# A change to a kernel

A Trainium2 kernel in raw Bass. Each change is traced through the code before it is run; then its result is given, and at the end why.

## The inputs

The reference program's inputs, by name, type and shape:

~~~text
x: float32 [2, 2048, 512]
ctx_1024: float32 [2, 128, 512]
L0_xattn_Wq: float32 [512, 512]
L0_xattn_bq: float32 [512]
L0_xattn_Wk: float32 [512, 512]
L0_xattn_bk: float32 [512]
L0_xattn_Wv: float32 [512, 512]
L0_xattn_bv: float32 [512]
L0_xattn_Wo: float32 [512, 512]
L0_xattn_bo: float32 [512]
L0_ffn_router_w: float32 [16, 512]
L0_ffn_correction_bias: float32 [16]
L0_ffn_gate_w: float32 [16, 512, 128]
L0_ffn_up_w: float32 [16, 512, 128]
L0_ffn_down_w: float32 [16, 128, 512]
L0_ffn_shared_gate_w: float32 [1024, 512]
L0_ffn_shared_up_w: float32 [1024, 512]
L0_ffn_shared_down_w: float32 [512, 1024]
~~~

## The kernel

This version passes the check below. Parts that the changes do not touch are left out, as marked.

~~~python
from contextlib import ExitStack
import numpy as np
import concourse.bass as bass
from concourse import mybir
F32 = mybir.dt.float32
F16 = mybir.dt.float16
ALU = mybir.AluOpType
ACT = mybir.ActivationFunctionType
AX_X = mybir.AxisListType.X
P = 128
B, L, D = 2, 2048, 512
M = 128
TOP_K = int(2 * np.log(L))
E, H = 16, 128
GROUPS, PER_GROUP, TOP_GROUPS, TOP_E = 4, 4, 2, 4
HS = 1024
SH = HS // H
KC = D // P
S = B * L
T = S // P
TB = 4
NB = S // (P * TB)
BLK = P * TB
NA = L // P
PTW = M + L + M
EARLY = L - BLK
STEPS = (((0, L // 2), (L // 2, EARLY)), ((0, EARLY),))
EPS = 1e-5
WS = 64.0
NP = S * TOP_E
BLOCKS = (NP + E * (P - 1)) // P
COLUMNS = BLOCKS + BLOCKS % 2
UNROLLED = 8
LOOPED = BLOCKS // UNROLLED - 1
WITH = 2
FIRST = 5
SPLIT = E // (FIRST - WITH)
HALF = NB // B
ORDER = (0, 2, 1, 3)
TURN_AT = (0, 2, 1, 3)
CW = 16
ATTEND = {1: 2, 3: 3, 5: 4, 7: 5, 9: 6, 11: 7}
NORM = {0: 1, **{g + 2: n for g, n in ATTEND.items()}}
THIRD_AHEAD = (3, 5)
ROUTE = {2: 1, **{g + 4: n for g, n in ATTEND.items()}}
CONVERT = {15: 1, **{g: 1 for g in range(17, 24)}, **{g: 1 for g in (25, 26, 28, 29, 31, 32, 35, 37)}}
PLACES = 22
HOT = {26: (0, 3), 27: (3, 6), 28: (6, 9), 29: (9, 11), 30: (11, 14), 31: (14, 17), 32: (17, 19), 33: (19, 22), 34: (22, 25),
       35: (25, 27), 36: (27, 30), 37: (30, 32)}
LAST = range(FIRST * SH, S // BLK * SH)
OLD = (6, 7, 7)
OUT_AT, IN_AT, QUARTER_AT = (10, 16, 22, 28), (36, 42, 48, 54), (60, 68, 76, 84)
OLD_IN = {-1: (0, 1), 0: (2, 3), 1: (4, 5), 2: (6, 7), 7: (8, 9), 9: (10, 11), 11: (12, 13), 12: (14, 15), 16: (16, 17), 18: (18, 19)}
X1_IN = {4: (24, 25), 5: (26, 27), 13: (28, 29), 14: (30, 31)}
TURN_IN = (3, 6, 8, 10)
PARTS_AT = (0, 4, *(6,) * 6, 4, *(6,) * 4, 4, 6, 6, 4, *(6,) * 6, 4)
RING = 4
SUM_AT = {(0, 0, 10): 1, (0, 0, 11): 2, **{(0, 1, n): i + 3 for i, n in enumerate((0, 1, 3, 4, 6, 7, 9, 10))},
          (1, 0, 11): 0, **{(1, 1, n): n + 11 for n in range(NA - 11)}}
WEIGHTS = {1: (3, 4), 2: (5,), 4: (6,), 5: (7,)}
WARM = 4
ID_MID = S / 2.0
ROUND = 12582912.0
GONE = -3.0e38
C_ID, C_ONES, C_J0, C_J1, C_IS, C_T = 0, 128, 132, 260, 388, 516
C_END = C_T + NA * P
R_EXP, R_BLK, R_TRI = 0, E, E + COLUMNS
R_END = R_TRI + P
def constants():
    c = np.zeros((P, C_END), np.float32)
    eye = np.eye(P, dtype=np.float32)
    c[:, C_ID:C_ID + P] = eye
    c[:, C_ONES:C_ONES + 4] = [1, 1, 1, -1]
    c[0, C_J0] = 1
    c[:, C_J1:C_J1 + P][1:, 1:] = eye[1:, 1:][::-1]
    scale = 1.0 / (4 * D)
    c[:, C_IS:C_IS + P] = eye * scale
    d = np.arange(L)
    hilbert = np.zeros(L)
    hilbert[1::2] = -2.0 / L / np.tan(np.pi * d[1::2] / L)
    q, p = np.arange(P)[:, None], np.arange(P)[None, :]
    for a in range(NA):
        c[:, C_T + a * P:C_T + (a + 1) * P] = scale * hilbert[(P * a + p - q) % L]
    r = np.zeros((P, R_END), np.float32)
    r[:, R_EXP:R_EXP + E] = np.arange(E)
    r[:, R_BLK:R_BLK + COLUMNS] = np.arange(COLUMNS)
    r[:, R_TRI:R_TRI + P] = q < p
    return c, r
class Links:
    def __init__(self, engine, semaphore):
        self.engine, self.semaphore, self.count = engine, semaphore, 0
    def start(self, instruction):
        self.count += 1
        instruction.then_inc(self.semaphore, 1)
    def wait(self):
        self.engine.wait_ge(self.semaphore, self.count)
    def done(self, instruction):
        self.start(instruction)
        self.wait()
def build(nc, x, ctxT, wk, wqT, wv, wo, biases, bo, cb, routerT, gu_w, dn_w, const, const_r, out):
    with ExitStack() as ctx:
        def sem(name):
            return ctx.enter_context(nc.semaphore(name))
        KB = 1024
        R1, R2, R3 = 48 * KB, 96 * KB, 65280
        arena = ctx.enter_context(nc.sbuf_tensor("arena", [P, (R1 + R2 + R3) // 4], F32))
        def view(offset, shape, dt=F32):
            n = int(np.prod(shape))
            v = arena[:, offset // 4:(offset + n * (2 if dt == F16 else 4)) // 4]
            if dt != F32:
                v = v.bitcast(dt)
            if len(shape) == 2:
                v = v.rearrange("p (a b) -> p a b", a=shape[0])
            elif len(shape) == 3:
                v = v.rearrange("p (a b c) -> p a b c", a=shape[0], b=shape[1])
            return v
        wk_sb, wq_sb = view(0, [KC, D]), view(8 * KB, [KC, D])
        wv_sb, wo_sb = view(16 * KB, [KC, D]), view(24 * KB, [KC, D])
        ctx_sb = view(32 * KB, [KC, B * M])
        kT, vT = view(36 * KB, [KC, B * M]), view(40 * KB, [KC, B * M])
        xn_b0 = view(0, [TB, D])
        gu_hi_s, gu_lo_s = view(0, [SH, 2 * D], F16), view(16 * KB, [SH, 2 * D], F16)
        dn_hi_s, dn_lo_s = view(32 * KB, [SH, D], F16), view(40 * KB, [SH, D], F16)
        o = R1
        x_sb = view(o, [T, D])
        xnT = [view(o + 64 * KB, [KC, BLK]), view(o + 72 * KB, [KC, BLK])]
        skew_c = [view(o + 80 * KB, [L]), view(o + 88 * KB, [L])]
        skew_d = [view(o + 88 * KB, [L]), view(24 * KB, [L])]
        xtb_c = view(o + 80 * KB, [2, 2 * KC, BLK], F16)
        gu_hi_r, gu_lo_r = view(o, [E, 2 * D], F16), view(o + 32 * KB, [E, 2 * D], F16)
        dn_hi_r, dn_lo_r = view(o + 64 * KB, [E, D], F16), view(o + 80 * KB, [E, D], F16)
        o1 = R1 + R2
        vo = view(o1 + 10368, [B, 2, D], F16)
        st = [view(o1 + 14464, [2, BLK], F16), view(o1 + 16512, [2, BLK], F16)]
        s_silu, s_h = view(o1, [BLK]), view(o1 + 2 * KB, [BLK])
        s_hb = view(o1 + 4 * KB, [2, 2, BLK], F16)
        zeros = view(o1, [BLK])
        scores = view(o1 + 8 * KB, [T * E])
        xtb_p = arena[:, (o1 + 10368) // 4:(o1 + 10368 + 32 * KB) // 4].bitcast(F16).rearrange(
            "p (j r) -> p j r", j=2)[:, :, 0:2 * KC * BLK].rearrange("p j (n q) -> p j n q", n=2 * KC)
        o2 = o1 + 18560
        pt = [view(o2, [PTW]), view(o1, [PTW])]
        c_sb, c_t = view(o2 + 9216, [C_T]), view(o2 + 16 * KB, [NA * P])
        hi16 = [view(o2, [TB, D], F16), view(o2 + 32 * KB, [TB, D], F16)]
        lo16 = [view(o2 + 4 * KB, [TB, D], F16), view(o + 76 * KB, [TB, D], F16)]
        biased, tmp, cnt, slot = (view(o2 + 2 * KB * i, [T * E]) for i in range(4))
        before_tile, so_far_b = view(o2, [(T + 1) * E], F16), view(o2 + 6 * KB, [T * E], F16)
        so_far = before_tile[:, E:]
# ... lines 149 to 164 left out
        top8_e = view(o + 91 * KB, [T, 8])
        picked = [view(o + 92 * KB + KB * i, [T * E], F16) for i in range(TOP_E)]
        hot_row = [view(o2 + KB * i, [TOP_E, P], F16) for i in range(4)]
        hot_blk = [view(o2 + 4 * KB + 2 * COLUMNS * TOP_E * i, [TOP_E, COLUMNS], F16) for i in range(3)]
        hot_blk.append(view(o1 + 8 * KB, [TOP_E, COLUMNS], F16))
        xgT = view(o3, [2, 2 * KC, P], F16)
        xd = [xg[:, 3, :], view(o1 + 4 * KB, [2 * D], F16)]
# ... lines 172 to 174 left out
        r_hb, r_hT = view(o3 + 10 * KB, [2, 2, H], F16), view(o3 + 11 * KB, [2, 2, P], F16)
        ybuf = [view(o + 8 * KB * r, [TOP_E, D]) for r in range(RING)]
        old = [view(o + 8 * KB * (RING + k), [TB, D]) for k in range(FIRST)]
        xt_end = view(o + 88 * KB, [2 * KC, BLK], F16)
        x1_end = {FIRST: x1b, **{k: view(o + 8 * KB * (RING + k - 1), [TB, D]) for k in range(FIRST + 1, NB)}}
        o4 = o3 + 12 * KB
        small = view(o4, [(R1 + R2 + R3 - o4) // 4])
        at = [0]
        def little(n, dt=F32):
            words = n if dt != F16 else (n + 1) // 2
            v = small[:, at[0]:at[0] + words]
            at[0] += words
            assert at[0] <= (R1 + R2 + R3 - o4) // 4
            return v if dt == F32 else v.bitcast(dt)
# ... lines 189 to 223 left out
        weights16 = little(2 * P, F16).rearrange("p (v n) -> p v n", v=2)
        places16 = little(COLUMNS, F16)
        token_id = little(T)
        token_now = little(8, I32)
        load_e, nblk, first_a, first_b, last_blk = (early[:, E * i:E * i + E] for i in range(5))
        bank = [ctx.enter_context(nc.psum_tensor(f"bank{i}", [P, 512], F32)) for i in range(8)]
        bank16 = [bk[:, :].bitcast(F16) for bk in bank]
        pt_dram = nc.dram_tensor("pt_dram", [B, P, PTW], F32)
        g_dram = nc.dram_tensor("g_dram", [B, 2, M + L], F16)
        xr_dram = nc.dram_tensor("xr_dram", [S, 2 * D], F16)
        x1_dram = nc.dram_tensor("x1_dram", [S, D], F32)
        x1s_dram = nc.dram_tensor("x1s_dram", [FIRST, P, TB, D], F32)
        y_dram = nc.dram_tensor("y_dram", [BLOCKS * P, D], F32)
        x_rows = x.rearrange("(q t p) d -> q p t d", t=TB, p=P)
        xr_rows = xr_dram.rearrange("(q t p) d -> q p t d", t=TB, p=P)
        x1_rows = x1_dram.rearrange("(q t p) d -> q p t d", t=TB, p=P)
        out_rows = out.rearrange("(q t p) d -> q p t d", t=TB, p=P)
        out_tiles = out.rearrange("(t p) d -> t p d", p=P)
        y_tiles = y_dram.rearrange("(n p) d -> n p d", p=P)
        def only(v, i, *rest):
            v = v[(slice(None), bass.ds(i, 1)) + rest]
            names = "abcd"[:len(v.shape) - 1]
            if len(v.shape) == 3:
                return v.rearrange("p a b -> p (a b)")
            return v.rearrange("p a b c -> p (a b) c")
        def item(d, i):
            d = d[bass.ds(i, 1)]
            if len(d.shape) == 3:
                return d.rearrange("a p n -> (a p) n")
            return d.rearrange("a p t n -> (a p) t n")
        def skewed(b, start, pitch, first, end):
            return bass.AP(pt_dram, b * P * PTW + start + first, [[pitch, P], [1, end - first]])
        s_const, s_tables, s_kw2 = sem("identity_in"), sem("tables_in"), sem("wk_in_2")
        s_kw, s_qw, s_vw, s_ow = (sem(n) for n in ("wk_in", "wq_in", "wv_in", "wo_in"))
        s_x = [sem(f"x_in{q}") for q in range(NB)]
        s_misc = sem("router_in")
        s_mm, s_mm_sb = sem("projection_done"), sem("projection_saved")
        s_var, s_std, s_xn = sem("var_ready"), sem("std_ready"), sem("xn_ready")
        s_nmr, s_xna = sem("shift_ready"), sem("xn_ready_by_act")
        s_tp, s_tp_sb = sem("transposed"), sem("transposes_saved")
        s_pt, s_pt_sb = sem("pt_done"), sem("pt_saved")
        s_ptw = [sem(f"pt_written{b}") for b in range(B)]
        s_pte = sem("pt_early_written")
        s_sk, s_sk2 = ([sem(f"skew_{part}_in{b}") for b in range(B)] for part in ("early", "late"))
        s_u, s_u_sb = sem("sums_done"), sem("sums_saved")
        s_ev, s_ev_sb = sem("even_done"), sem("even_saved")
        s_mT, s_mT_sb = sem("mean_done"), sem("mean_saved")
        s_cand, s_cand_in = sem("candidates_ready"), sem("candidates_in")
        s_best, s_exp = sem("best_ready"), sem("exp_done")
        s_list, s_list_in, s_tile_exp = sem("chosen_ready_by_tile"), sem("chosen_in_by_tile"), sem("tile_exp_done")
        s_total, s_inv = sem("total_spread"), sem("total_inverted")
        s_g, s_gw = sem("g_ready"), sem("g_written")
        s_xbo, s_warm, s_vo = sem("x_plus_bo"), sem("zeros_ready"), sem("vo_low_ready")
        s_st = [sem("circulant_in0"), sem("circulant_in1")]
        s_at, s_x1, s_bn = sem("attention_done"), sem("x1_ready"), sem("bn_stats_done")
        s_mv, s_rstd = sem("moments_ready"), sem("rstd_ready")
        s_xn0, s_hi0, s_lo0 = sem("block0_xn2_ready"), sem("block0_hi_ready"), sem("block0_lo_ready")
        s_var2, s_std2, s_xn2 = sem("var2_ready"), sem("std2_ready"), sem("xn2_ready")
        s_hi, s_lo = sem("xn2_hi_ready"), sem("xn2_lo_ready")
        s_tp2 = sem("xn2_turned")
        s_lg, s_lgs, s_lgl = sem("logits_done"), sem("logits_saved"), sem("low_logits_saved")
        s_x1w = sem("x1_written")
        s_xrw = [sem("xr_written0"), sem("xr_written1")]
        s_stage = [sem(f"stage_in{i}") for i in range(4)]
        s_stage_r = [sem("routed_stage_in0"), sem("routed_stage_in1")]
        s_whi, s_wlo = sem("shared_w_hi"), sem("shared_w_lo")
        s_wrd_r = sem("routed_w_read")
        s_whi_r, s_wlo_r = sem("routed_w_hi"), sem("routed_w_lo")
        s_rt = sem("router_split")
        s_sig, s_chosen, s_rank = sem("scores_ready"), sem("chosen_ready"), sem("ranks_done")
        s_sofar = sem("chosen_so_far_ready")
        s_expert, s_picked = sem("block_experts_ready"), sem("picked_used")
        s_hot, s_hot_used, s_tok = sem("one_hot_ready"), sem("one_hot_used"), sem("tokens_ready")
        s_token_now = sem("tokens_copied")
        s_ids = sem("token_ids_ready")
        s_dve = sem("dve_step")
        s_xt, s_x1i = sem("xt_in"), sem("x1_in")
        s_r0, s_r0a, s_r0d = sem("rows0_turned"), sem("rows0_saved_by_act"), sem("rows0_saved_by_dve")
        s_xq = {k: sem(f"xt_quarters_in{k}") for k in (FIRST + 1, FIRST + 2)}
        s_sg, s_su, s_ss, s_sh32 = sem("shared_gate"), sem("shared_up"), sem("shared_silu"), sem("shared_h32")
        s_shh, s_shl, s_sd = sem("shared_h_hi"), sem("shared_h_lo"), sem("shared_down")
        s_x1s, s_x1sw = sem("x1s_ready"), sem("x1s_written")
        s_xg = [sem(f"rows_gathered{r}") for r in range(3)]
        s_xd, s_dt = ([sem(f"fourth_rows_{n}{h}") for h in range(2)] for n in ("gathered", "turned"))
        s_tx, s_txe = sem("rows_turned"), sem("turned_rows_saved")
        s_rg, s_rs, s_rh = sem("routed_gate_up"), sem("routed_silu"), sem("routed_h32")
        s_ht, s_hte = sem("routed_h_turned"), sem("routed_h_turned_saved")
        s_rhh, s_rhl = sem("routed_h_hi"), sem("routed_h_lo")
        s_rd, s_ye = sem("routed_down"), sem("y_saved")
        s_yw = [sem(f"y_written{r}") for r in range(4)]
        s_yg = [sem(f"y_gathered{r}") for r in range(RING)]
        s_old = [sem(f"x1s_in{k}") for k in range(FIRST)]
        s_x1e = [sem(f"x1_in_late{k}") for k in range(NB - FIRST - 1)]
        s_ylast = [sem(f"last_y_gathered{e}") for e in range(TOP_E)]
        s_cmb = sem("result_added")
        s_fin = sem("last_down_done")
        s_out = sem("out_written")
        turns = []
        for k, olds in enumerate(OLD):
            turns += [(FIRST + k, (FIRST + k) * TB + t) for t in range(TB)]
            turns += [(FIRST + k, m) for m in range(sum(OLD[:k]), sum(OLD[:k + 1]))]
        of_block = [[n for n, (k, m) in enumerate(turns) if k == FIRST + b] for b in range(len(OLD))]
        def result(m):
            return old[m // TB][:, m % TB, :] if m < FIRST * TB else x1_end[m // TB][:, m % TB, :]
        block = ctx.enter_context(nc.Block())
        PARTS = ((0, 0), (0, 1), (1, 0))
        GATE_UP = ((0, 1), (6, 7))
        BANKS_FREE = (2, 0, 3, 1)
        FIRST_G = (3, 4, 5, 6)
        def stage_of(n):
            return n % 2 if n < TB else 2 + n % 2
        def on_tensor(s):
            return 3 * (s // 4) + s % 4
        def gate_up_bank(s, n):
            return bank[(6 if isinstance(s, int) and s < 2 else 2) + n % 2]
        def written(r):
            return 16 * len(range(r, BLOCKS, 4))
        def settled(engine):
            engine.wait_ge(s_const, 16)
        @block.sync
        def _(sp):
            def x_in(q):
                sp.dma_start(x_sb[:, TB * q:TB * q + TB, :], x_rows[q]).then_inc(s_x[q], 16)
            sp.dma_start(ctx_sb, ctxT).then_inc(s_kw, 16)
            sp.dma_start(wk_sb[:, 0:KC // 2, :], wk[:, 0:KC // 2, :]).then_inc(s_kw, 16)
            sp.dma_start(wk_sb[:, KC // 2:KC, :], wk[:, KC // 2:KC, :]).then_inc(s_kw2, 16)
            sp.dma_start(bias_sb, biases).then_inc(s_kw2, 16)
            x_in(0)
            sp.dma_start(wq_sb, wqT).then_inc(s_qw, 16)
            sp.dma_start(c_sb[:, 0:C_J0], const[:, 0:C_J0]).then_inc(s_const, 16)
            for q in range(1, HALF):
                x_in(q)
            sp.dma_start(c_sb[:, C_J0:C_T], const[:, C_J0:C_T]).then_inc(s_tables, 16)
            sp.dma_start(c_t, const[:, C_T:C_END]).then_inc(s_tables, 16)
            x_in(HALF)
            sp.dma_start(bo_sb, bo).then_inc(s_misc, 16)
            sp.dma_start(rt32, routerT).then_inc(s_misc, 16)
            sp.dma_start(cb_sb, cb).then_inc(s_misc, 16)
            sp.dma_start(cr_sb, const_r).then_inc(s_misc, 16)
            x_in(HALF + 1)
            sp.dma_start(wv_sb, wv).then_inc(s_vw, 16)
            def skew_early(n):
                lo, hi = STEPS[0][n]
                sp.wait_ge(s_pt_sb, hi // BLK)
                sp.dma_start(pt_dram[0][:, M + lo:M + hi], pt[0][:, M + lo:M + hi]).then_inc(s_ptw[0], 16)
                sp.wait_ge(s_ptw[0], 16 * (n + 1))
                sp.dma_start(skew_c[0][:, max(lo - M, 0):hi - M], skewed(0, 2 * M - 1, PTW - 1, max(lo - M, 0), hi - M)
                             ).then_inc(s_sk[0], 16)
                sp.dma_start(skew_d[0][:, max(lo, M):hi], skewed(0, 1, PTW + 1, max(lo, M), hi)).then_inc(s_sk[0], 16)
            def skew_late(b):
                sp.wait_ge(s_pt_sb, 4 * (b + 1))
                sp.dma_start(pt_dram[b][:, M + EARLY:PTW], pt[b][:, M + EARLY:PTW]).then_inc(s_ptw[b], 16)
                sp.dma_start(pt_dram[b][:, 0:M], pt[b][:, 0:M]).then_inc(s_ptw[b], 16)
                sp.wait_ge(s_ptw[b], 16 * (2 if b else len(STEPS[0]) + 2))
                sp.dma_start(skew_c[b][:, EARLY - M:L], skewed(b, 2 * M - 1, PTW - 1, EARLY - M, L)).then_inc(s_sk2[b], 16)
                sp.dma_start(skew_d[b][:, EARLY:L], skewed(b, 1, PTW + 1, EARLY, L)).then_inc(s_sk2[b], 16)
                sp.dma_start(skew_d[b][:, 0:M], skewed(b, 1, PTW + 1, 0, M)).then_inc(s_sk2[b], 16)
            def candidates_in(b):
                sp.wait_ge(s_cand, b + 1)
                sp.dma_start(row_c[b][0:1, :].rearrange("o (a n) -> o a n", n=CW), cand[0:NA, :]).then_inc(s_cand_in, 16)
            def chosen_in(b):
                sp.wait_ge(s_list, b + 1)
                sp.dma_start(chosen_l[0:NA, :], row_l[b][0:1, :].rearrange("o (a n) -> o a n", n=CW + 1)
                             ).then_inc(s_list_in, 16)
            def delays(b):
                sp.wait_ge(s_g, b + 1)
                sp.dma_start(g_dram[b, :, M:M + L].rearrange("v (a p) -> a v p", p=P), weights16[0:NA]).then_inc(s_gw, 16)
                sp.dma_start(g_dram[b:b + 1, :, 0:M], weights16[NA - 1:NA]).then_inc(s_gw, 16)
                sp.wait_ge(s_gw, 32 * (b + 1))
            def circulant(k, j):
                at = (k // HALF) * 2 * (M + L) + k % HALF * BLK + 1
                sp.dma_start(st[j], bass.AP(g_dram, at, [[1, P], [M + L, 2], [1, BLK]])).then_inc(s_st[j], 16)
            def x1_out(k):
                sp.wait_ge(s_x1, TB * (k + 1))
                sp.dma_start(x1_rows[k], x_sb[:, k * TB:k * TB + TB, :]).then_inc(s_x1w, 16)
            def second_norm_out(k, j):
                sp.wait_ge(*((s_hi, k) if k else (s_hi0, TB)))
                sp.dma_start(xr_rows[k][:, :, 0:D], hi16[j]).then_inc(s_xrw[j], 16)
                sp.wait_ge(*((s_lo, k) if k else (s_lo0, TB)))
                sp.dma_start(xr_rows[k][:, :, D:2 * D], lo16[j]).then_inc(s_xrw[j], 16)
            def next_circulant(k):
                sp.wait_ge(s_at, TB * (k - 1))
                circulant(k, k % 2)
            def turned(k, dst):
                sp.wait_ge(s_xrw[k % 2], 32 * (k // 2 + 1))
                return sp.dma_start_transpose(dst, xr_dram[k * BLK:(k + 1) * BLK, :])
            def for_router(k):
                sp.wait_ge(s_lg, k)
                turned(k, router_rows).then_inc(s_tp2, 16)
            def turned_in(k, dst):
                if k > 1:
                    sp.wait_ge(s_xt, 16 * (k - 1))
                turned(k, dst).then_inc(s_xt, 16)
            def x1_in(k):
                sp.dma_start(x1b, x1_rows[k]).then_inc(s_x1i, 16)
            def x1s_out(k):
                sp.wait_ge(s_x1s, TB * (k + 1))
                sp.dma_start(x1s_dram[k], x1b).then_inc(s_x1sw, 16)
            def routed_weights(n, j):
                if not isinstance(n, int) or n >= 2:
                    sp.wait_ge(s_wlo_r, n - 1)
                sp.dma_start(stage_r[j][:, 0:2 * D], item3(gu_w, SH + n)).then_inc(s_stage_r[j], 16)
                sp.dma_start(stage_r[j][:, 2 * D:3 * D], item3(dn_w, SH + n)).then_inc(s_stage_r[j], 16)
            def item3(d, i):
                return d[bass.ds(i, 1)].rearrange("a p n -> (a p) n")
# ... lines 429 to 487 left out
            def later_turned_in(k):
                turned_in(k, xtb_p[:, (k - WITH) % 2, :, :])
            def next_x1_in(k):
                sp.wait_ge(s_x1sw, 16 * (k + 1))
                x1_in(k + 1)
# ... lines 493 to 499 left out
            def y_out(s, r):
                sp.wait_ge(s_ye, s + 1)
                sp.dma_start(item(y_tiles, s), y_sb[r]).then_inc(s_yw[r], 16)
            def turn_fourth(g, h):
                settled(sp)
                sp.wait_ge(s_xd[h], 16 * (g // 2 + 1))
                if g >= 2:
                    sp.wait_ge(s_rg, 4 * g - 4)
                sp.dma_start_transpose(xdT[h], xd[h]).then_inc(s_dt[h], 16)
            def x1s_tile_out(k, t):
                sp.wait_ge(s_x1s, TB * k + BANKS_FREE.index(t) + 1)
                sp.dma_start(x1s_dram[k][:, t, :], x1b[:, t, :]).then_inc(s_x1sw, 16)
            def x1_tile_in(k, t):
                sp.dma_start(x1b[:, t, :], x1_rows[k][:, t, :]).then_inc(s_x1i, 16)
            def quarter_turned_in(k, dst, t):
                sp.dma_start_transpose(dst[:, :, t * P:t * P + P], xr_dram[(k * TB + t) * P:(k * TB + t + 1) * P, :]
                                       ).then_inc(s_xq[k], 16)
# ... lines 517 to 534 left out
            def old_in(k, t):
                sp.dma_start(old[k][:, t, :], x1s_dram[k][:, t, :]).then_inc(s_old[k], 16)
            def x1_late_in(k, t):
                sp.dma_start(x1_end[k][:, t, :], x1_rows[k][:, t, :]).then_inc(s_x1e[k - FIRST - 1], 16)
            def result_out(m):
                sp.dma_start(out_tiles[m], result(m)).then_inc(s_out, 16)
            def own_out(k):
                for t in range(TB):
                    sp.wait_ge(s_x1s, TB * k + t + 1)
                    result_out(k * TB + t)
# ... lines 545 to 551 left out
            loads(-1)
            for n, (k, m) in enumerate(turns):
                sp.wait_ge(s_cmb, TOP_E * (n + 1))
                if m < FIRST * TB:
                    result_out(m)
# ... lines 557 to 562 left out
        def _(pe):
            mm, turn = nc.tensor.matmul, nc.tensor.transpose
            def project(dst, lhs, rhs):
                for k in range(KC):
                    last = mm(dst, lhs(k), rhs(k), start=(k == 0), stop=(k == KC - 1))
                last.then_inc(s_mm, 1)
# ... lines 569 to 585 left out
            def column(v, k, b):
                return v[:, k, b * M:b * M + M]
            SUMS = (bank[6][:, 0:2 * NA], bank[4][:, 0:2 * NA])
            def skewed_sum(b, a):
                dst = SUMS[b][:, 2 * a:2 * a + 2]
                mm(dst, skew_c[b][:, a * P:a * P + P], c_sb[:, C_ONES:C_ONES + 2], start=True, stop=False)
                return mm(dst, skew_d[b][:, a * P:a * P + P], c_sb[:, C_ONES + 2:C_ONES + 4], start=False, stop=True)
            def project_and_sum(dst, lhs, rhs, tiles):
                for k in range(KC):
                    last = mm(dst, lhs(k), rhs(k), start=(k == 0), stop=(k == KC - 1))
                    if k < len(tiles):
                        summed = skewed_sum(0, tiles[k])
                last.then_inc(s_mm, 1)
                return summed
            def second_g_and_sum(c, tiles):
                project_and_sum(bank[4][:, c * M:c * M + M], lambda k: wq_sb[:, k, c * P:c * P + P],
                                lambda k: column(kT, k, 1), tiles)
            def value_part_and_sum(c, tiles):
                return project_and_sum(bank[5][:, c * M:c * M + M], lambda k: wv_sb[:, k, c * P:c * P + P],
                                       lambda k: column(ctx_sb, k, 0), tiles)
            def second_k(c):
                project(bank[7][:, c * M:c * M + M], lambda k: wk_sb[:, k, c * P:c * P + P], lambda k: column(ctx_sb, k, 1))
            def second_g(c):
                project(bank[4][:, c * M:c * M + M], lambda k: wq_sb[:, k, c * P:c * P + P], lambda k: column(kT, k, 1))
            def value_part(b, dst, c):
                project(dst[:, c * M:c * M + M], lambda k: wv_sb[:, k, c * P:c * P + P], lambda k: column(ctx_sb, k, b))
            def value_out(b, dst):
                project(dst[:, :], lambda k: column(vT, k, b), lambda k: wo_sb[:, k, :])
            def even_parts(b):
                pe.wait_ge(s_u_sb, 3 * (b + 1))
                e = bank[7][:, 0:2 * NA].rearrange("p (v a) -> p v a", v=2)
                mm(e, c_sb[:, C_ID:C_ID + P], sums, start=True, stop=False)
                mm(e, c_sb[:, C_J0:C_J0 + P], mirrored[:, :, 0:NA], start=False, stop=False)
                mm(e, c_sb[:, C_J1:C_J1 + P], mirrored[:, :, 1:NA + 1], start=False, stop=True).then_inc(s_ev, 1)
# ... lines 620 to 627 left out
            def spread_total(b, dst):
                pe.wait_ge(s_exp, b + 1)
                mm(dst, ones_row[0:1, :], total[0:1, :], start=True, stop=True).then_inc(s_total, 1)
            def attention(n, t, b):
                for m, (sv, vp) in enumerate(PARTS):
                    last = mm(bank[b][:, :], st[n % 2][:, sv, t * P:t * P + P], vo[:, n // HALF, vp, :],
                              start=(m == 0), stop=(m == 2))
                last.then_inc(s_at, 1)
# ... lines 636 to 784 left out
            def places():
                pe.wait_ge(s_sofar, 1)
                mm(bank[6][:, :], tri16, chosen, start=True, stop=False)
                mm(bank[6][:, :], ones16, before_tile[:, 0:T * E], start=False, stop=True)
                mm(bank[7][:, 0:E], ones16, so_far[:, (T - 1) * E:T * E], start=True, stop=True).then_inc(s_rank, 1)
            def tokens(tiles):
                for t in range(*tiles):
                    pe.wait_ge(s_hot, t + 1)
                    for i in range(TOP_E):
                        last = mm(bank[6][:, 0:COLUMNS], hot_row[t % 4][:, i, :], hot_blk[t % 4][:, i, :],
                                  start=(t == i == 0), stop=(t == T - 1 and i == TOP_E - 1))
                    last.then_inc(s_hot_used, 1)
            def next_attention(n, t):
                if t == 0:
                    pe.wait_ge(s_st[n % 2], 16 * (n // 2 + 1))
                pe.wait_ge(s_x1, n * TB + t)
                attention(n, t, 6)
# ... lines 802 to 853 left out
            def experts(at):
                return nc.values_load_multi_w_load_instructions(
                    blocks_e[0:1, bass.ds(at, 8)], engines=[mybir.EngineType.PE], min_val=0, max_val=E - 1,
                    skip_runtime_bounds_check_because="VectorE counts at most E - 1 experts before a block")[1]
# ... lines 858 to 958 left out
        def _(act):
            A = nc.scalar.activation
# ... lines 961 to 969 left out
            def first_std(q):
                act.wait_ge(s_var, q + 1)
                A(std8[q], var8[q], ACT.Sqrt).then_inc(s_std, 1)
# ... lines 973 to 987 left out
            def save_columns(dst, c, b, src, bias):
                if bias is None:
                    op = A(dst[:, c, b * M:b * M + M], src, ACT.Copy)
                else:
                    op = A(dst[:, c, b * M:b * M + M], src, ACT.Identity, bias=bias_sb[:, bias * KC + c:bias * KC + c + 1])
                op.then_inc(s_mm_sb, 1)
# ... lines 994 to 1034 left out
            def best_exp(b):
                act.wait_ge(s_best, b + 1)
                if b:
                    act.wait_ge(s_total, b)
                A(top_e[0:1, :], best[0:1, :], ACT.Exp, bias=negmax[0:1, :], accum_out=total[0:1, :]).then_inc(s_exp, 1)
            def tile_exp(b):
                act.wait_ge(s_list_in, 16 * (b + 1))
                if b:
                    act.wait_ge(s_gw, 32 * b)
                act.wait_ge(s_mT_sb, b + 1)
                A(weights[0:NA, :], meanT[0:NA, :], ACT.Exp, bias=chosen_l[0:NA, CW:CW + 1]).then_inc(s_tile_exp, 1)
# ... lines 1046 to 1058 left out
            def second_std(k):
                act.wait_ge(s_var2, k + 1)
                A(std, var_eps, ACT.Sqrt).then_inc(s_std2, 1)
            def second_hi(k, j):
                act.wait_ge(s_xn2, TB * k)
                if k >= 2:
                    act.wait_ge(s_xrw[j], 32 * (k // 2))
                A(hi16[j], xn, ACT.Copy).then_inc(s_hi, 1)
            def save_logits(k):
                act.wait_ge(s_lg, k + 1)
                dst = early if k < 2 else scores
                both = bank[7][:, 256:256 + 2 * TB * E].rearrange("p (t v e) -> p t v e", v=2, e=E)
                A(dst[:, k * TB * E:k * TB * E + TB * E].rearrange("p (t e) -> p t e", e=E), both[:, :, 1, :], ACT.Copy
                  ).then_inc(s_lgl, 1)
# ... lines 1073 to 1107 left out
            def silu(g):
                act.wait_ge(s_sg, g + 1)
                act.wait_ge(s_sh32, g)
                A(s_silu, bank[0][:, :], ACT.Silu, scale=1.0 / WS).then_inc(s_ss, 1)
            def h_hi(g):
                act.wait_ge(s_sh32, g + 1)
                if g >= 2:
                    act.wait_ge(s_sd, g - 1)
                A(s_hb[:, g % 2, 0, :], s_h, ACT.Copy).then_inc(s_shh, 1)
# ... lines 1117 to 1167 left out
            def save_y(s, n, before):
                act.wait_ge(s_rd, s + 1)
                if not isinstance(before, int) or before:
                    act.wait_ge(s_yw[n % 4], 16 * before)
                A(y_sb[n % 4], bank[6 + n % 2][:, :], ACT.Copy, scale=1.0 / WS).then_inc(s_ye, 1)
# ... lines 1173 to 1193 left out
        def _(dve):
            link = Links(dve, s_dve)
            V = nc.vector
            def save_sums(b):
                dve.wait_ge(s_u, b + 1)
                u = bank[4 if b else 6][:, 0:2 * NA].rearrange("p (a v) -> p v a", v=2)
                V.tensor_copy(sums, u).then_inc(s_u_sb, 1)
                V.tensor_copy(mirrored[:, :, 0:1], u[:, :, 0:1]).then_inc(s_u_sb, 1)
                V.tensor_copy(mirrored[:, :, 1:NA + 1], u[:, :, ::-1]).then_inc(s_u_sb, 1)
            def save_even(b):
                dve.wait_ge(s_ev, b + 1)
                V.tensor_copy(even_s, bank[7][:, 0:NA]).then_inc(s_ev_sb, 1)
                V.tensor_copy(even_w[:, 0:NA], bank[7][:, NA:2 * NA]).then_inc(s_ev_sb, 1)
                V.tensor_copy(even_w[:, NA:2 * NA], bank[7][:, NA:2 * NA]).then_inc(s_ev_sb, 1)
            def save_mean(b):
                dve.wait_ge(s_mT, b + 1)
                if b:
                    dve.wait_ge(s_tile_exp, b)
                V.tensor_copy(meanT[0:NA, :], bank[7][0:NA, 64:64 + P]).then_inc(s_mT_sb, 1)
# ... lines 1213 to 1251 left out
            def vo_low(b):
                dve.wait_ge(s_mm_sb, 23 + 5 * b)
                V.tensor_tensor(vo[:, b, 1, :], bank[5 if b else 7][:, :], vo[:, b, 0, :], ALU.subtract).then_inc(s_vo, 1)
            def invert_total(b):
                dve.wait_ge(s_total, b + 1)
                V.reciprocal(inv_b[:, b:b + 1], bank[6][:, 0:1] if b == 0 else bank[7][:, 200:201]).then_inc(s_inv, 1)
            def stats_of(q, tiles):
                dve.wait_ge(s_x[q], 16)
                for t in tiles:
                    link.start(V.bn_stats(stats[:, t, :], x_sb[:, q * TB + t, :]))
# ... lines 1262 to 1342 left out
            def save_rows(s, n, p):
                j = on_tensor(n) % 2
                dve.wait_ge(s_tx, p + 1)
                if not isinstance(s, int) or s >= 4 or n == 2:
                    dve.wait_ge(s_rg, s - (1 if n % 4 == 2 else 2))
                V.tensor_copy(xgT[:, j, :, :], bank16[j].rearrange("p (n q) -> p n q", n=2 * KC)).then_inc(s_txe, 1)
# ... lines 1349 to 1451 left out
            def tiles(v, n=E):
                return v.rearrange("p (t e) -> p t e", e=n)
# ... lines 1454 to 1496 left out
            expert = cr_sb[:, R_EXP:R_EXP + E].unsqueeze(1).broadcast_to([P, T, E])
            for i in range(TOP_E):
                link.start(V.tensor_tensor(tiles(picked[i]), expert, top8_e[:, :, i:i + 1].broadcast_to([P, T, E]),
                                           ALU.is_equal))
# ... lines 1501 to 1506 left out
            def counted_with(src, dst, d):
                link.start(V.tensor_copy(dst[:, 0:d * E], src[:, 0:d * E]))
                link.done(V.tensor_tensor(dst[:, d * E:], src[:, d * E:], src[:, 0:(T - d) * E], ALU.add))
            link.start(V.memset(before_tile[:, 0:E], 0.0))
            counted_with(chosen, so_far, 1)
            counted_with(so_far, so_far_b, 2)
            w3 = pair_w.rearrange("p (i t) -> p i t", i=TOP_E)
            for i in range(TOP_E):
                link.done(V.tensor_tensor(tmp, picked[i], scores, ALU.mult))
                link.done(V.tensor_reduce(w3[:, i, :], tiles(tmp), AX_X, ALU.add))
                if i in (0, 2):
                    chunk(21 + i // 2)
                if i == 0:
# ... lines 1520 to 1522 left out
                    V.engine_nop().then_inc(s_sofar, 1)
            link.done(V.tensor_reduce(tmp[:, 0:T], pair_w.rearrange("p (i t) -> p t i", i=TOP_E), AX_X, ALU.add))
            link.done(V.tensor_scalar(tmp[:, 0:T], tmp[:, 0:T], 1e-20, None, ALU.add))
            link.done(V.reciprocal(tmp[:, T:2 * T], tmp[:, 0:T]))
            link.done(V.tensor_tensor(w3, w3, tmp[:, T:2 * T].unsqueeze(1).broadcast_to([P, TOP_E, T]), ALU.mult))
            chunk(23)
            dve.wait_ge(s_rank, 1)
            def whole(v, src, low):
                link.done(V.tensor_scalar(v, src, 1.0 / P, low, ALU.mult, ALU.add))
                link.done(V.tensor_scalar(v, v, ROUND, ROUND, ALU.add, ALU.subtract))
# ... lines 1533 to 1541 left out
            link.done(V.tensor_tensor(first_b, last_blk, nblk, ALU.subtract))
            link.done(V.tensor_scalar(first_b, first_b, float(P), None, ALU.mult))
            link.done(V.tensor_tensor(tiles(slot), bank[6][:, :].rearrange("p (t e) -> p t e", e=E),
                                      first_b.unsqueeze(1).broadcast_to([P, T, E]), ALU.add))
            chunk(24)
            sl3 = pair_slot.rearrange("p (i t) -> p i t", i=TOP_E)
            for i in range(TOP_E):
                link.done(V.tensor_tensor(tmp, picked[i], slot, ALU.mult))
                link.done(V.tensor_reduce(sl3[:, i, :], tiles(tmp), AX_X, ALU.add))
            V.engine_nop().then_inc(s_picked, 1)
            chunk(25)
            whole(pair_blk, pair_slot, -0.5 + 0.5 / P)
            link.start(V.tensor_copy(row_of, pair_slot))
            link.done(V.scalar_tensor_tensor(pair_row, pair_blk, -float(P), pair_slot, ALU.mult, ALU.add))
            row3 = pair_row.rearrange("p (i t) -> p i t", i=TOP_E)
            def one_hots(t):
                q = t % 4
                if t >= 4:
                    dve.wait_ge(s_hot_used, t - 3)
                V.tensor_tensor(hot_row[q], places16[:, 0:P].unsqueeze(1).broadcast_to([P, TOP_E, P]),
                                row3[:, :, t:t + 1].broadcast_to([P, TOP_E, P]), ALU.is_equal)
                for e in range(TOP_E):
                    last = V.tensor_scalar(hot_blk[q][:, e, :], places16, pair_blk[:, t + e * T:t + e * T + 1],
                                           token_id[:, t:t + 1], ALU.is_equal, ALU.mult)
                last.then_inc(s_hot, 1)
            one_hots(0)
            for g, of_chunk in HOT.items():
                chunk(g)
                for t in range(max(of_chunk[0], 1), of_chunk[1]):
                    one_hots(t)
            chunk(38)
            dve.wait_ge(s_hot_used, T)
            V.tensor_scalar(token_of, bank[6][:, 0:COLUMNS], ID_MID, None, ALU.add).then_inc(s_tok, 1)
            link.done(V.memset(counted, 0.0))
            for e in range(E - 1):
                link.done(V.scalar_tensor_tensor(counted, cr_sb[:, R_BLK:R_BLK + COLUMNS], last_blk[:, e:e + 1],
                                                 counted, ALU.is_ge, ALU.add))
            link.start(V.memset(blocks_e[:, COLUMNS:COLUMNS + 8], 0))
            link.done(V.tensor_copy(blocks_e[:, 0:COLUMNS], counted))
            V.engine_nop().then_inc(s_expert, 1)
            chunk(39)
            def hidden(s, n):
                j = n % 2
                dve.wait_ge(s_rs, s + 1)
                if not isinstance(s, int) or s >= 2:
                    dve.wait_ge(s_rhh, s - 1)
                    dve.wait_ge(s_rhl, s - 1)
                V.scalar_tensor_tensor(r_h[:, j, :], gate_up_bank(s, n)[:, H:2 * H], 1.0 / WS, r_silu[:, j, :], ALU.mult, ALU.mult
                                       ).then_inc(s_rh, 1)
                dve.wait_ge(s_rhh, s + 1)
                V.tensor_tensor(r_hb[:, j, 1, :], r_h[:, j, :], r_hb[:, j, 0, :], ALU.subtract).then_inc(s_rhl, 1)
            def save_h(s, n):
                j = n % 2
                dve.wait_ge(s_ht, s + 1)
                if not isinstance(s, int) or s >= 2:
                    dve.wait_ge(s_rd, s - 1)
                V.tensor_copy(r_hT[:, j, :, :], bank16[4 + j][:, 0:2 * P].rearrange("p (v q) -> p v q", v=2)
                              ).then_inc(s_hte, 1)
            save_rows(1, 1, 1)
            hidden(0, 0)
            shared_sum(FIRST - 1, BANKS_FREE[0:2])
            save_rows(2, 2, 2)
            hidden(1, 1)
            shared_sum(FIRST - 1, BANKS_FREE[2:3])
            save_h(0, 0)
            shared_sum(FIRST - 1, BANKS_FREE[3:4])
            for s in range(1, UNROLLED):
                if (s + 2) % 4 != 3:
                    save_rows(s + 2, s + 2, on_tensor(s + 2))
                hidden(s + 1, s + 1)
                save_h(s, s)
            with dve.Fori(1, LOOPED + 1) as i:
                for n in range(UNROLLED):
                    if (n + 2) % 4 != 3:
                        save_rows(UNROLLED * i + n + 2, n + 2, 6 * i + on_tensor(n + 2))
                    hidden(UNROLLED * i + n + 1, n + 1)
                    save_h(UNROLLED * i + n, n)
            for s in range(UNROLLED * (LOOPED + 1), BLOCKS):
                if s + 2 < BLOCKS and (s + 2) % 4 != 3:
                    save_rows(s + 2, s + 2, on_tensor(s + 2))
                if s == BLOCKS - 2:
                    save_h(s, s)
                    hidden(s + 1, s + 1)
                    continue
                if s + 1 < BLOCKS:
                    hidden(s + 1, s + 1)
                save_h(s, s)
            def combine(p):
                n, e = p // TOP_E, p % TOP_E
                k, m = turns[n]
                if n == len(turns) - 1:
                    dve.wait_ge(s_ylast[e], 16)
                elif e == 0:
                    dve.wait_ge(s_yg[n % RING], 16 * TOP_E * (n // RING + 1))
                if e == 0:
                    if m < FIRST * TB:
                        dve.wait_ge(s_old[m // TB], 16 * TB)
                    elif k == FIRST:
                        dve.wait_ge(s_x1i, 16 * (FIRST + TB))
                    else:
                        dve.wait_ge(s_x1e[k - FIRST - 1], 16 * TB)
                else:
                    dve.wait_ge(s_cmb, p)
                acc, w = result(m), pair_w[:, m + e * T:m + e * T + 1]
                V.scalar_tensor_tensor(acc, ybuf[n % RING][:, e, :], w, acc, ALU.mult, ALU.add).then_inc(s_cmb, 1)
            def hidden_at(n, between):
                dve.wait_ge(s_ss, n + 1)
                dve.wait_ge(s_su, n + 1)
                dve.wait_ge(s_shh, n)
                dve.wait_ge(s_shl, n)
                V.scalar_tensor_tensor(s_h, bank[GATE_UP[n % 2][1]][:, :], 1.0 / WS, s_silu, ALU.mult, ALU.mult
                                       ).then_inc(s_sh32, 1)
                for p in between:
                    combine(p)
                dve.wait_ge(s_shh, n + 1)
                V.tensor_tensor(s_hb[:, n % 2, 1, :], s_h, s_hb[:, n % 2, 0, :], ALU.subtract).then_inc(s_shl, 1)
            def sum_at(k):
                dve.wait_ge(s_cmb, TOP_E * (of_block[k - FIRST][TB - 1] + 1))
                if k < NB - 1:
                    dve.wait_ge(s_sd, SH * (k + 1))
                for t in range(TB):
                    if k == NB - 1:
                        dve.wait_ge(s_fin, t + 1)
                    acc = x1_end[k][:, t, :]
                    V.scalar_tensor_tensor(acc, bank[2 + t][:, :], 1.0 / WS, acc, ALU.mult, ALU.add).then_inc(s_x1s, 1)
            for n in LAST:
                k, c = n // SH, n % SH
                at = n - LAST[0]
                parts = range(sum(PARTS_AT[:at]), sum(PARTS_AT[:at + 1]))
                ahead = 0 if c == 0 else 1
                hidden_at(n, parts[:ahead])
                if c == 0 and k > FIRST:
                    sum_at(k - 1)
                for p in parts[ahead:]:
                    combine(p)
            sum_at(NB - 1)
        @block.gpsimd
        def _(pool):
            pool.iota(token_int, pattern=[[P, T]], base=0, channel_multiplier=1).then_inc(s_ids, 1)
            pool.wait_ge(s_misc, 64)
            def add_bo(q):
                pool.wait_ge(s_xn, 2 * (q + 1))
                pool.wait_ge(s_xna, 2 * (q + 1))
                for t in range(TB):
                    xq = x_sb[:, q * TB + t, :]
                    pool.tensor_tensor(xq, xq, bo_sb, ALU.add).then_inc(s_xbo, 1)
            def second_norm_lo(k, j):
                pool.wait_ge(s_hi, k)
                if k >= 2:
                    pool.wait_ge(s_xrw[j], 32 * (k // 2))
                pool.tensor_tensor(lo16[j], xn, hi16[j], ALU.subtract).then_inc(s_lo, 1)
            def shared_weights_in(n):
                j = stage_of(n)
                pool.dma_start(stage_gu[j], gu_w[n]).then_inc(s_stage[j], 16)
                pool.dma_start(stage_dn[j], dn_w[n]).then_inc(s_stage[j], 16)
            pool.wait_ge(s_xn, 2 * 4)
            for q in range(5):
                add_bo(q)
            pool.wait_ge(s_mm, 18)
            pool.wait_ge(s_st[0], 16)
            for n in range(2):
                shared_weights_in(n)
            add_bo(5)
            pool.wait_ge(s_lo0, TB)
            add_bo(6)
            pool.wait_ge(s_pte, 16)
            pool.wait_ge(s_u, 1)
            pool.wait_ge(s_mm, 28)
            pool.dma_start(skew_c[1][:, 0:EARLY - M], skewed(1, 2 * M - 1, PTW - 1, 0, EARLY - M)).then_inc(s_sk[1], 16)
            pool.dma_start(skew_d[1][:, M:EARLY], skewed(1, 1, PTW + 1, M, EARLY)).then_inc(s_sk[1], 16)
            pool.wait_ge(s_wlo, 1)
            shared_weights_in(2)
            add_bo(7)
            pool.wait_ge(s_wlo, 2)
            shared_weights_in(3)
            pool.wait_ge(s_pt, NB)
            pool.wait_ge(s_sk2[1], 48)
            for n in range(4, 6):
                shared_weights_in(n)
            pool.wait_ge(s_shl, 1)
            second_norm_lo(1, 1)
            for n in range(6, SH):
                pool.wait_ge(s_wlo, n - 1)
                shared_weights_in(n)
            for n in range(2, NB):
                second_norm_lo(n, n % 2)
            def routed_weights_lo(n, j):
                pool.wait_ge(s_whi_r, n + 1)
                pool.tensor_tensor(only(gu_lo_r, n), stage_r[j][:, 0:2 * D], only(gu_hi_r, n), ALU.subtract)
                pool.tensor_tensor(only(dn_lo_r, n), stage_r[j][:, 2 * D:3 * D], only(dn_hi_r, n), ALU.subtract
                                   ).then_inc(s_wlo_r, 1)
            for first in (0, E // 2):
                if first:
                    pool.wait_ge(s_picked, 1)
                with pool.Fori(first // 2, (first + E // 2) // 2) as i:
                    for j in range(2):
                        routed_weights_lo(2 * i + j, j)
            pool.wait_ge(s_tok, 1)
            def copy_tokens(s, r):
                pool.tensor_copy(token_now[:, r:r + 1], token_of[:, bass.ds(s, 1)]).then_inc(s_token_now, 1)
            def gather(s, r, at, dst, done, following):
                pool.wait_ge(s_token_now, at + 1)
                if following is not None:
                    copy_tokens(following, (r + 1) % 8)
                pool.indirect_dma_start(
                    out=dst, out_offset=None, in_=xr_dram[:, :],
                    in_offset=bass.IndirectOffsetOnAxis(ap=token_now[:, r:r + 1], axis=0)).then_inc(done, 16)
            IN_EIGHT = (3, 0, 1, 2, 7, 4, 5, 6)
            order = [s for g in range(0, BLOCKS, 4) for s in (g + 3, g, g + 1, g + 2) if s < BLOCKS]
            def gather_known(at):
                s = order[at]
                if s % 4 == 3:
                    dst, done = xd[s // 4 % 2], s_xd[s // 4 % 2]
                    if s == 7:
                        pool.wait_ge(s_sd, FIRST * SH)
                    if s > 7:
                        pool.wait_ge(s_dt[s // 4 % 2], 16 * (s // 8))
                else:
                    dst, done = xg[:, s % 4, :], s_xg[s % 4]
                    if s >= 4:
                        pool.wait_ge(s_tx, on_tensor(s) - 2)
                gather(s, at % 8, at, dst, done, order[at + 1] if at + 1 < BLOCKS else None)
            copy_tokens(order[0], 0)
            for at in range(UNROLLED):
                gather_known(at)
            with pool.Fori(1, LOOPED + 1) as i:
                for r, n in enumerate(IN_EIGHT):
                    if n % 4 == 3:
                        dst, done = xd[n // 4], s_xd[n // 4]
                        pool.wait_ge(s_dt[n // 4], 16 * i)
                    else:
                        dst, done = xg[:, n % 4, :], s_xg[n % 4]
                        pool.wait_ge(s_tx, 6 * i + on_tensor(n) - 2)
                    after = UNROLLED * i + IN_EIGHT[r + 1] if r < 7 else UNROLLED * i + UNROLLED + IN_EIGHT[0]
                    gather(UNROLLED * i + n, r, UNROLLED * i + r, dst, done, after)
            for at in range(UNROLLED * (LOOPED + 1), BLOCKS):
                gather_known(at)
            for r in range(4):
                pool.wait_ge(s_yw[r], written(r))
            pool.wait_ge(s_rd, BLOCKS)
            for n, (k, m) in enumerate(turns):
                if n >= RING:
                    pool.wait_ge(s_cmb, TOP_E * (n - RING + 1))
                for e in range(TOP_E):
                    pool.indirect_dma_start(
                        out=ybuf[n % RING][:, e, :], out_offset=None, in_=y_dram[:, :],
                        in_offset=bass.IndirectOffsetOnAxis(ap=row_of[:, e * T + m:e * T + m + 1], axis=0)
                    ).then_inc(s_ylast[e] if n == len(turns) - 1 else s_yg[n % RING], 16)
def kernel(x, ctx_1024, L0_xattn_Wq, L0_xattn_bq, L0_xattn_Wk, L0_xattn_bk, L0_xattn_Wv, L0_xattn_bv,
           L0_xattn_Wo, L0_xattn_bo, L0_ffn_router_w, L0_ffn_correction_bias, L0_ffn_gate_w, L0_ffn_up_w,
           L0_ffn_down_w, L0_ffn_shared_gate_w, L0_ffn_shared_up_w, L0_ffn_shared_down_w):
    import concourse.bacc as bacc
    from concourse.bass_utils import run_bass_kernel_spmd
    def chunks(w):
        w = np.asarray(w)
        return np.ascontiguousarray(w.reshape(-1, P, w.shape[-1]).transpose(1, 0, 2))
    def columns(v):
        return np.asarray(v).reshape(-1, P).T
    def rows(v):
        return np.ascontiguousarray(np.broadcast_to(np.asarray(v)[None, :], (P, len(v))))
    ctx = np.asarray(ctx_1024)[:, ::-1, :].reshape(B * M, D)
    gate = np.concatenate([np.asarray(L0_ffn_shared_gate_w).reshape(SH, H, D).transpose(0, 2, 1),
                           np.asarray(L0_ffn_gate_w)])
    up = np.concatenate([np.asarray(L0_ffn_shared_up_w).reshape(SH, H, D).transpose(0, 2, 1),
                         np.asarray(L0_ffn_up_w)])
    gu = np.concatenate([gate, up], axis=2).reshape(SH + E, KC, P, 2 * H).transpose(0, 2, 1, 3)
    dn = np.concatenate([np.asarray(L0_ffn_shared_down_w).T.reshape(SH, H, D), np.asarray(L0_ffn_down_w)])
    const, const_r = constants()
    arrays = {
        "x": np.ascontiguousarray(np.asarray(x).reshape(S, D)),
        "ctxT": chunks(ctx.T),
        "wk": chunks(L0_xattn_Wk), "wqT": chunks(np.asarray(L0_xattn_Wq).T),
        "wv": chunks(L0_xattn_Wv), "wo": chunks(L0_xattn_Wo),
        "biases": np.ascontiguousarray(np.concatenate(
            [columns(L0_xattn_bq), columns(L0_xattn_bk), columns(L0_xattn_bv)], axis=1)),
        "bo": rows(L0_xattn_bo), "cb": rows(L0_ffn_correction_bias),
        "routerT": np.ascontiguousarray(chunks(np.asarray(L0_ffn_router_w).T).reshape(P, KC * E)),
        "gu_w": np.ascontiguousarray(gu.reshape(SH + E, P, 2 * D)),
        "dn_w": np.ascontiguousarray(dn),
        "const": const, "const_r": const_r,
    }
    nc = bacc.Bacc("TRN2", target_bir_lowering=False, num_devices=1)
    args = {n: nc.dram_tensor(f"in_{n}", a.shape, F32, kind="ExternalInput").ap() for n, a in arrays.items()}
    out = nc.dram_tensor("out", (S, D), F32, kind="ExternalOutput").ap()
    build(nc, out=out, **args)
    got = run_bass_kernel_spmd(nc, [{f"in_{n}": a for n, a in arrays.items()}], core_ids=[0])
    return got.results[0]["out"].reshape(B, L, D)
~~~

## The check

Each version is built for the chip and then run in the instruction-level simulator with its race detector on. The run must end, and the outputs must be finite and agree with the reference within bounds. A version can fail by a data race, a semaphore race, a deadlock, NaN or inf, wrong values, a read of memory that it has not written, or a refusal by the build. The simulator fills memory that was never written with NaN and refuses most reads of bytes that still belong to an earlier tile. The race detector takes semaphore waits and drains, with what follows from them, as order. Queue order serves between TensorE's matmuls and transposes, except in the row-tile case below; on another engine it does not order a compute instruction's write after an earlier compute instruction's read, whatever the distance. It also counts as data races, when nothing orders them, two engines on one PSUM bank and 32-partition quadrant, reads included; two matmuls from different row tiles of one tiling mode into one bank and quadrant; and two Pool instructions in which different Q7 cores both read or both write the same 16 partitions, the cores being counted from each operand's start partition. A wait on an engine's compute instruction covers its earlier compute instructions. Most reads of SBUF or PSUM bytes last written under another tensor's name are refused, padding included.

## Change 1, to the kernel above

~~~diff
--- before.py
+++ after.py
@@ -55,6 +55,7 @@
 TURN_IN = (3, 6, 8, 10)
 PARTS_AT = (0, 4, *(6,) * 6, 4, *(6,) * 4, 4, 6, 6, 4, *(6,) * 6, 4)
 RING = 4
+IN_FLIGHT = 3
 SUM_AT = {(0, 0, 10): 1, (0, 0, 11): 2, **{(0, 1, n): i + 3 for i, n in enumerate((0, 1, 3, 4, 6, 7, 9, 10))},
           (1, 0, 11): 0, **{(1, 1, n): n + 11 for n in range(NA - 11)}}
 WEIGHTS = {1: (3, 4), 2: (5,), 4: (6,), 5: (7,)}
@@ -1779,10 +1780,18 @@
             for r in range(4):
                 pool.wait_ge(s_yw[r], written(r))
             pool.wait_ge(s_rd, BLOCKS)
+            def landed(i):
+                n, e = i // TOP_E, i % TOP_E
+                if n == len(turns) - 1:
+                    pool.wait_ge(s_ylast[e], 16)
+                else:
+                    pool.wait_ge(s_yg[n % RING], 16 * (TOP_E * (n // RING) + e + 1))
             for n, (k, m) in enumerate(turns):
                 if n >= RING:
                     pool.wait_ge(s_cmb, TOP_E * (n - RING + 1))
                 for e in range(TOP_E):
+                    if n * TOP_E + e >= IN_FLIGHT:
+                        landed(n * TOP_E + e - IN_FLIGHT)
                     pool.indirect_dma_start(
                         out=ybuf[n % RING][:, e, :], out_offset=None, in_=y_dram[:, :],
                         in_offset=bass.IndirectOffsetOnAxis(ap=row_of[:, e * T + m:e * T + m + 1], axis=0)
~~~

### Trace

1. Hunks in order.
- Hunk 1 adds the constant `IN_FLIGHT = 3`. It touches no buffer.
- Hunk 2 adds `landed(i)` on the Pool queue, with waits on `s_ylast[e]` or `s_yg[n % RING]`. It calls `landed` before each final gather whose flat index is at least 3. Shapes, buffers (`ybuf`, `row_of`, `y_dram`) and increments stay the same.

2. Sizes. `OLD = (6, 7, 7)` sums to 20. `turns` holds 3 blocks of 4 own tiles plus 20 old ones, which is 32 entries, so n runs 0..31. With `TOP_E` = 4 there are 128 gathers, j = 0..127. `RING` = 4. Gathers of n < 31 add 16 to `s_yg[n % 4]`; those of n = 31 add 16 to `s_ylast[e]`.

3. Are the indices and names legal? `landed` is called with i = j - 3, from 0 to 124. i = 124 is n = 31, e = 0, giving `s_ylast[0]` at 16, which gather 124 alone raises. `turns`, `s_yg` and `s_ylast` are defined before the block. No new operand or memory appears, so space and operand rules are untouched.

4. Can the new waits hang? Each wait names a gather issued three places earlier on the same queue.
- j = 3: `s_yg[0] >= 16`, with gathers 0, 1 and 2 already issued, which can bring 48.
- j = 6: i = 3, `s_yg[0] >= 64`, and all four gathers of n = 0 are issued.
- j = 16 (n = 4): the old `s_cmb >= 4` comes first, then i = 13 (n = 3, e = 1), `s_yg[3] >= 32`, with gathers 12..15 issued.
- j = 67 (n = 16, e = 3): i = 64 (n = 16, e = 0), `s_yg[0] >= 16 * (16 + 1)` = 272; 256 came from n = 0, 4, 8, 12.
- j = 127: `s_ylast[0] >= 16`.

Every target is reachable from DMAs already issued. VectorE's `combine` for turn n needs only the gathers of turn n and earlier combines, so no cycle forms.

5. Is the data in `ybuf` still ordered? VectorE waits `s_yg[n % RING]` for `16 * TOP_E * (n // RING + 1)`, the full total of the slot. The next turn on that slot issues only after `wait_ge(s_cmb, TOP_E * (n - RING + 1))`, whose combines had waited for that total. Reads and overwrites stay ordered by the old lines, and the new waits only delay issue. Values are therefore not harmed.

6. Which increments can meet the wait at j = 3? The wait is `s_yg[0] >= 16`. Gathers 0, 1 and 2 have all been issued to `s_yg[0]`, with no wait between them: j = 0, 1, 2 skip `landed`. Each adds 16 on completion. If gather 1 or 2 completes first, the threshold is met without gather 0. The wait's meaning, "gather 0 landed", does not follow from the count.

7. Could queue order close this? All three are issued by Pool, on one queue. The Trainium skill's DMA page says DMAs through the same engine are not ordered in completion, and that two in-flight DMAs sharing a semaphore can satisfy a count meant for the earlier one; it prescribes one semaphore per in-flight slot. Issue order therefore closes nothing.

8. Does the same occur elsewhere? At j = 4, i = 1 wants 32 while gathers 0..3 may all be outstanding: any two can meet it. At j = 5, i = 2 wants 48 from any three of four. At j = 6 the target 64 is the complete total, so it is unambiguous. The pattern repeats for e = 0, 1, 2 of turns 0..30. The `s_ylast` wait is sound, with one DMA per semaphore.

9. Does the earlier code lean on partial totals of concurrent DMAs? In the printed lines, waits on shared DMA semaphores take sums: `s_misc` 64, `s_gw` `32 * (b + 1)`, `s_xrw` `32 * (k // 2)`, `s_yg` `16 * TOP_E * ...`. `skew_early` waits for each `s_ptw[0]` write before issuing the next. No printed line tolerates the ambiguous form.

10. Weighing. Omitted bodies (`loads`, `chunk` and others) do not increment `s_yg` in any line shown, and do not affect this finding. No hang, data race or wrong value follows. The fault met first is at j = 3, where three unordered increments can each satisfy `s_yg[0] >= 16`; it lies in the program on every schedule. A semaphore race is the expected result.

Verdict before the run: it fails with a semaphore race (chance of passing: 8 in 100).

### Result

The version failed with a semaphore race.

~~~text
SemaphoreRace: Pool (I-21980) waits for semaphore $238 y_gathered0 >= 16, which can be met by Pool (I-21971) (incremented it to 16) and also by Pool (I-21977) (incremented it to 48): on hardware the wait may pass after either.
~~~

## Trying a fix

Step 6 found it: `y_gathered0 >= 16` is `landed(0)` on `s_yg[0]`; I-21971 and I-21977 are two of the gathers it lists. Step 8 gives the repeats. Each semaphore needs one gather in flight; indexing `s_yg` by `e` supplies that, with VectorE's wait following.

~~~diff
--- before.py
+++ after.py
@@ -313,5 +313,5 @@
         s_rd, s_ye = sem("routed_down"), sem("y_saved")
         s_yw = [sem(f"y_written{r}") for r in range(4)]
-        s_yg = [sem(f"y_gathered{r}") for r in range(RING)]
+        s_yg = [sem(f"y_gathered{e}") for e in range(TOP_E)]
         s_old = [sem(f"x1s_in{k}") for k in range(FIRST)]
         s_x1e = [sem(f"x1_in_late{k}") for k in range(NB - FIRST - 1)]
@@ -1633,6 +1633,6 @@
                 if n == len(turns) - 1:
                     dve.wait_ge(s_ylast[e], 16)
-                elif e == 0:
-                    dve.wait_ge(s_yg[n % RING], 16 * TOP_E * (n // RING + 1))
+                else:
+                    dve.wait_ge(s_yg[e], 16 * (n + 1))
                 if e == 0:
                     if m < FIRST * TB:
@@ -1786,5 +1786,5 @@
                     pool.wait_ge(s_ylast[e], 16)
                 else:
-                    pool.wait_ge(s_yg[n % RING], 16 * (TOP_E * (n // RING) + e + 1))
+                    pool.wait_ge(s_yg[e], 16 * (n + 1))
             for n, (k, m) in enumerate(turns):
                 if n >= RING:
@@ -1796,5 +1796,5 @@
                         out=ybuf[n % RING][:, e, :], out_offset=None, in_=y_dram[:, :],
                         in_offset=bass.IndirectOffsetOnAxis(ap=row_of[:, e * T + m:e * T + m + 1], axis=0)
-                    ).then_inc(s_ylast[e] if n == len(turns) - 1 else s_yg[n % RING], 16)
+                    ).then_inc(s_ylast[e] if n == len(turns) - 1 else s_yg[e], 16)
 def kernel(x, ctx_1024, L0_xattn_Wq, L0_xattn_bq, L0_xattn_Wk, L0_xattn_bk, L0_xattn_Wv, L0_xattn_bv,
            L0_xattn_Wo, L0_xattn_bo, L0_ffn_router_w, L0_ffn_correction_bias, L0_ffn_gate_w, L0_ffn_up_w,
~~~

Gather j shares `s_yg[e]` with j - 4, whose landing Pool awaited before issuing j - 1. Each increment is therefore ordered after those counted by the Pool and VectorE waits. Each `combine` now awaits its own gather, and `s_cmb` still guards slot reuse. The semaphore count is unchanged, and the highest target is 496, below the old 512. The remaining risk is a left-out line that uses `s_yg` with its former totals, which seems unlikely. Chance of passing: 92 in 100.

The patched version passed the check.

The pass confirms that no wait on `s_yg` is ambiguous any longer; the patched version was not run on a chip. The patch cures the fault: the limit of three gathers stays whole, and each `combine` waits for its own gather instead of the turn's total at `e == 0`. Nothing is given up. The forecast's "seems unlikely" was a guess at left-out lines; the run showed no trouble from them.

## Why change 1 failed

A wait for a count names a DMA only when every increment that it does not count is ordered after the wait, or after the increments that it counts. The rule is settled from the tools; the Trainium skill's DMA page gives one way to keep it, a semaphore per in-flight slot.

Before the change these lines were protected: `s_yg` was awaited only for a turn's full `16 * TOP_E`, and a slot's next turn issued only after `s_cmb`.

By the code, a chip could lose only the intended limit of three gathers in flight, where single increments of several unfinished gathers add up to the count: `combine` still waits for the full total and `s_cmb` still guards reuse of `ybuf`, so the data stay right (not run).

The trace in hindsight. Step 6 decided it, and step 7 rightly denied queue order. Recounted: 32 turns, 128 gathers, 272 at gather 67, i up to 124. One sentence of step 4 is too narrow: `combine` does not need only the gathers of its turn and earlier combines, since at e = 0 it also waits for `s_old`, `s_x1i` or `s_x1e`. The finding does not rest on it. The failing run confirms the ambiguity only for the wait of step 6, the first that the checker met; the later waits of step 8 are not shown separately, and the patched version changes them all at once. Step 5 holds and is why the data would stay right. Step 10 set the left-out bodies aside, and the finding does not rest on them.

To carry over. When a change adds a wait for part of the total of a DMA semaphore, count the DMAs on it that may be outstanding at that wait; if an increment that the wait does not count is ordered neither after the wait nor after those that it counts, the wait does not tell which DMA has landed.
